# A change to a kernel

A Trainium2 kernel in Tile. Each change is traced through the code before it is run; then its result is given, and at the end why.

## The inputs

From the reference program:

~~~python
kernel_name = 'mk_gnn_resnorm_d1_gnn_r8_14d9f1'
_drawn_inputs = setup_inputs
def setup_inputs(seed: int=0):
    np.random.seed(seed)
    _w = jnp.asarray
    def _rec_inputs():
        import jax
        import jax.numpy as jnp
        _gk = jax.random.key(seed)
        x = -0.0006008 + 1.001 * jax.random.normal(jax.random.fold_in(_gk, 1), (6250, 256), jnp.float32)
        src = jax.random.randint(jax.random.fold_in(_gk, 2), (100000,), 0, 6250, jnp.int32)
        dst = jax.random.randint(jax.random.fold_in(_gk, 3), (100000,), 0, 6250, jnp.int32)
        _o = jnp.argsort(dst, stable=True)
        src = src[_o]
        dst = dst[_o]
        return (x, src, dst)
    x, src, dst = _rec_inputs()
    def _L0_gnn_setup():
        import jax, jax.numpy as jnp
        import numpy as np
        N_NODES = 1250
        N_EDGES = 40000
        D = 256
        key = jax.random.key(seed)
        k1, k2, k3, k4, k5 = jax.random.split(key, 5)
        x = jax.random.normal(k1, (N_NODES, D), dtype=jnp.float32)
        src = jax.random.randint(k2, (N_EDGES,), 0, N_NODES, dtype=jnp.int32)
        dst = jax.random.randint(k3, (N_EDGES,), 0, N_NODES, dtype=jnp.int32)
        s = 1.0 / np.sqrt(D)
        theta_w = jax.random.uniform(k4, (D, D), jnp.float32, -s, s)
        theta_b = jnp.zeros((D,), jnp.float32)
        phi_w = jax.random.uniform(k5, (D, D), jnp.float32, -s, s)
        phi_b = jnp.zeros((D,), jnp.float32)
        return {'x': x, 'src': src, 'dst': dst, 'theta_w': theta_w, 'theta_b': theta_b, 'phi_w': phi_w, 'phi_b': phi_b}
    _L0_gnn_all = _L0_gnn_setup()
    _L0_gnn_in = {k: v for k, v in _L0_gnn_all.items() if k in ('theta_w', 'theta_b', 'phi_w', 'phi_b')}
    del _L0_gnn_all
    return {'x': x, 'src': src, 'dst': dst, 'L0_gnn_theta_w': _L0_gnn_in['theta_w'], 'L0_gnn_theta_b': _L0_gnn_in['theta_b'], 'L0_gnn_phi_w': _L0_gnn_in['phi_w'], 'L0_gnn_phi_b': _L0_gnn_in['phi_b']}
def setup_inputs(seed=0):
    import zlib
    import numpy as np
    out = dict(_drawn_inputs(seed))
    spreads = {'L0_gnn_theta_b': (0.0, 0.1), 'L0_gnn_phi_b': (0.0, 0.1)}
    factors = {}
    for name, (base, spread) in spreads.items():
        noise = np.random.default_rng([zlib.crc32(name.encode()), seed]).standard_normal(out[name].shape)
        drawn = base * np.exp(spread * noise) if base else spread * noise
        out[name] = jnp.asarray(drawn.astype(out[name].dtype))
    for name, factor in factors.items():
        out[name] = (out[name] * factor).astype(out[name].dtype)
    return out
~~~

## The kernel

This version passes the check below. Parts that the changes do not touch are left out, as marked.

~~~python
from contextlib import ExitStack
import concourse.bass as bass
import concourse.tile as tile
from concourse import mybir
from concourse._compat import with_exitstack
FP = mybir.dt.float32
I32 = mybir.dt.int32
I16 = mybir.dt.int16
BF = mybir.dt.bfloat16
HF = mybir.dt.float16
FR = mybir.dt.float32r
AF = mybir.ActivationFunctionType
# ... lines 13 to 15 left out
DRAM = bass.MemoryType.DRAM
P = 128
BIG2 = 3.0e38
EPS = 1e-5
STEPS = 8
WORK_FIRST = 20.0
WORK_PER_HALF = 2.05
HALVES_AT_RUNS = 2
EARLY_SHARES = 12
RING = 6
# ... lines 26 to 32 stand in the diff
KB = 3
SLOT = 512
DVE_HOTS = 1
SPREAD = 0.97
CHOICE_R = 24
WORD = 1 << 13
# ... lines 39 to 43 left out
RUNS_BEHIND = 3
NODE_BITS = 6
ROWS_AT = 2
TERMS_AT = 4
X_AHEAD = 4
WANTS = 3
# ... lines 50 to 56 stand in the diff
SPREAD_AT = 2
# ... lines 58 to 64 stand in the diff
SCAN_FROM = 1 << 17
CARRY_GROUPS = 5
CARRY_AT = 9
FAR = 1000000.0
GENERAL_STEPS = 17
LOWEST = -1.0e30
# ... lines 71 to 150 left out
def general_path(tc, x, theta_w, pick, bias_terms, out, b_rows, src_list, dst_list, ident, n_edges):
    nc = tc.nc
    N, D = x.shape
    T = -(-n_edges // (P * GENERAL_STEPS)) * GENERAL_STEPS
# ... lines 155 to 158 left out
    KC = D // P
    x_main = x[: P * Q, :].rearrange("(p q) d -> p q d", q=Q)
    out_main = out[: P * Q, :].rearrange("(p q) d -> p q d", q=Q)
    with ExitStack() as ctx:
        const = ctx.enter_context(tc.tile_pool(name="g_const", bufs=1))
        dram = ctx.enter_context(tc.tile_pool(name="g_dram", bufs=1, space=DRAM))
        work = ctx.enter_context(tc.tile_pool(name="g_work", bufs=2))
        gathered = ctx.enter_context(tc.tile_pool(name="g_gathered", bufs=2))
        psum = ctx.enter_context(tc.tile_pool(name="g_psum", bufs=2, space=PSUM))
        ps_place = ctx.enter_context(tc.tile_pool(name="g_ps_place", bufs=1, space=PSUM))
        maxima = dram.tile([P * T, D], FP, name="g_maxima")
# ... lines 170 to 180 left out
        caps = const.tile([P, T], FP, name="g_caps")
        nc.vector.tensor_tensor(caps, chunk, ids[:, :T], op=ALU.is_equal)
        nc.vector.tensor_scalar(caps, caps, 0.5, BIG2, op0=ALU.subtract, op1=ALU.mult)
# ... lines 184 to 254 left out
        rows = work.tile([P, 2, P], FP, name="g_rows")
        for i, c in enumerate((chunk[:, T - 1 : T], chunk[:, 0:1])):
            ps = psum.tile([P, KC, P], FP, name="g_ps")
            nc.tensor.transpose(ps[:, 0, :], c.to_broadcast([P, P]), ident)
            nc.vector.tensor_copy(rows[:, i, :], ps[:, 0, :])
        nc.vector.memset(carry_caps, 0.0)
        for i in range(7):
            s = 1 << i
            nc.vector.tensor_tensor(carry_caps[:, i, : P - s], rows[:, 0, : P - s], rows[:, 0, s:], op=ALU.is_equal)
        nc.vector.tensor_tensor(carry_caps[:, 7, : P - 1], rows[:, 0, : P - 1], rows[:, 1, 1:], op=ALU.is_equal)
        nc.vector.tensor_scalar(carry_caps, carry_caps, 0.5, BIG2, op0=ALU.subtract, op1=ALU.mult)
        maxima_t = maxima.rearrange("(p t) d -> p t d", t=T)
        last = None
        for t0 in range(0, T, GENERAL_STEPS):
            g = gathered.tile([P, GENERAL_STEPS, D], FP, name="g_g")
            for i in range(GENERAL_STEPS):
                t = t0 + i
                nc.gpsimd.indirect_dma_start(
                    out=g[:, i, :],
                    out_offset=None,
                    in_=b_rows,
                    in_offset=bass.IndirectOffsetOnAxis(ap=src_i[:, t : t + 1], axis=0),
                )
            for i in range(GENERAL_STEPS):
                t = t0 + i
                if last is not None:
                    nc.vector.scalar_tensor_tensor(
                        g[:, i, :], last, caps[:, t : t + 1], g[:, i, :], op0=ALU.min, op1=ALU.max
                    )
                last = g[:, i, :]
            nc.sync.dma_start(maxima_t[:, t0 : t0 + GENERAL_STEPS, :], g)
        ps = psum.tile([P, KC, P], FP, name="g_ps")
        for k in range(KC):
            nc.tensor.transpose(ps[:, k, :], last[:, k * P : (k + 1) * P], ident)
# ... lines 289 to 291 left out
        def capped_tails(to, i, n):
            caps_i = carry_caps[:, i : i + 1, :n].to_broadcast([P, KC, n])
            nc.vector.tensor_tensor(to, tails[:, :, :n], caps_i, op=ALU.min)
# ... lines 295 to 351 left out
def inverse_root(nc, inv, var, root, step):
# ... lines 353 to 355 left out
    nc.vector.tensor_tensor(step, inv, inv, op=ALU.mult)
    nc.vector.tensor_tensor(step, step, var, op=ALU.mult)
    nc.vector.tensor_scalar(step, step, -0.5, 1.5, op0=ALU.mult, op1=ALU.add)
    nc.vector.tensor_tensor(inv, inv, step, op=ALU.mult)
@with_exitstack
def gnn_kernel(ctx: ExitStack, tc: tile.TileContext, x, src, dst, theta_w, theta_b, phi_w, phi_b, out):
    nc = tc.nc
    N, D = x.shape
    E = src.shape[0]
    T = -(-E // P)
    KC = D // P
    OWN = P * TILES
# ... lines 368 to 372 left out
    TR = TILES * R
# ... lines 374 to 376 left out
    CHUNKS = [(at, min(CW, OWN - at)) for at in range(0, OWN, CW)]
    EDGES = 1 << SORT_BITS
    NONE_1 = P * T1
    slot_code = lambda i: i + i // SLOT_ROWS * (SLOT - SLOT_ROWS)
    assert D == 2 * P and LEFT1 > 0 and OWN % 512 == 0 and TILES < 64 and P * T1 < E and WINDOW < E
    assert (P - 1) * T + 1 < E <= P * T and N < ID_MASK and P * T <= EDGES and E + 8 * P <= EDGES
# ... lines 383 to 389 stand in the diff
    ps_misc = body.enter_context(tc.tile_pool(name="ps_misc", bufs=2, space=PSUM))
# ... lines 391 to 404 stand in the diff
        return [LAST] + [(part, j, min(width, n - j)) for part, n in main for j in range(0, n, width)]
    def node_rows(t, part, j0, n):
        if (part, j0, n) == LAST:
            return t[P * Q1 : N1, :].rearrange("p (o d) -> p o d", o=1)
        base, tiles = (0, Q1) if part == 1 else (N1, TILES)
        return flat(t, (base + j0) * D, [[tiles * D, P], [D, n], [1, D]])
    def present(t, part, j0, n):
        return t[: LEFT1 if (part, j0, n) == LAST else P, :n, :]
    def iota(t, step, base, per_partition):
        return nc.gpsimd.iota(
            t,
            pattern=[[step, t.shape[1]]],
# ... lines 417 to 422 left out
        after = mybir.DependencyInfo(mybir.DependencyClass.NoSync, mybir.DependencyReason.DATA)
        tc.add_manual_dep(one.ins, name, after, reason=reason)
# ... lines 425 to 435 left out
    def gather(to, table, offsets, wait_for=None):
        one = nc.gpsimd.indirect_dma_start(
            out=to, out_offset=None, in_=table, in_offset=bass.IndirectOffsetOnAxis(ap=offsets, axis=0)
        )
        in_turn(one)
        if wait_for is not None:
            after = mybir.DependencyInfo(mybir.DependencyClass.Sync, mybir.DependencyReason.DATA)
            tc.add_manual_dep(one.ins, wait_for, after, reason="rows that are used")
        issued = latest[0]
        if paused[0]:
            in_turn(iota(pause, 1, 0, 0))
        return issued
    def hold(k):
        return used[-2] if held[0] and k % 2 == 0 else None
    def gather_run(to, table, offsets):
        n, total = to.shape[1], table.shape[0]
        indirect(to, flat(table, 0, [[total, 1], [1, total]]), bass.IndirectOffsetOnAxis(ap=offsets, axis=1))
    src_1 = const.tile([P, T1], I32, name="src_1")
    nc.sync.dma_start(src_1, flat(src, 0, [[T1, P], [1, T1]]))
    gathered = body.enter_context(tc.tile_pool(name="gathered", bufs=RING))
    groups = [(t0, min(STEPS, T1 - t0)) for t0 in range(0, T1, STEPS)]
    ring_tiles = {}
    def gather_group(i, table, a=0, b=STEPS):
        paused[0] = i >= PAUSED_FROM
        t0, n = groups[i]
        if i not in ring_tiles:
            ring_tiles[i] = gathered.tile([P, STEPS, D], FP, name="g")
        return [
            gather(ring_tiles[i][:, k, :], table, src_1[:, t0 + k : t0 + k + 1], hold(k)) for k in range(a, min(b, n))
# ... lines 465 to 484 left out
    in_turn(iota(starts, TILES, N1 - 1 + TILES, 0))
    in_turn(iota(first_node, 0, N1, TILES))
# ... lines 487 to 500 left out
    def add_up(per_partition, to):
        ps = misc()[0:1, 0:1]
        nc.tensor.matmul(ps, per_partition, ones, start=True, stop=True)
        nc.vector.tensor_copy(to, ps)
# ... lines 505 to 510 left out
    bad = const.tile([P, 10], FP, name="bad")
    descents = search.tile([P, T + 1], FP, name="descents")
    below = search.tile([P, T + 1], FP, name="below")
    n_descents = bad[:, 9:10]
# ... lines 515 to 521 left out
    index = tables.enter_context(tc.tile_pool(name="index", bufs=1, side="right"))
    dst_w = index.tile([P, WINDOW], I32, name="dst_w")
    src_w = index.tile([P, WINDOW], I32, name="src_w")
    search_product, window_found, windows_fetched = [None], [None], [None]
    kept_stored, b_stored = [None], [None]
    def search_edges():
# ... lines 528 to 530 left out
        nc.vector.tensor_scalar(last_node, first_node, TILES - 1.0, None, op0=ALU.add)
# ... lines 532 to 535 left out
        one = nc.vector.tensor_tensor(descents, dst_i[:, : T + 1], dst_i[:, 1:], op=ALU.is_gt)
# ... lines 537 to 546 left out
        nc.vector.tensor_scalar(counts[:, 0:1], end, -float(WINDOW), 0.0, op0=ALU.add, op1=ALU.max)
        one = nc.vector.tensor_scalar(window, counts[:, 0:1], float(E - WINDOW), None, op0=ALU.min)
        nc.vector.tensor_scalar(bad[:, 0:1], end, float(WINDOW), None, op0=ALU.is_lt)
        window_found[0] = one.ins.name
        gather_run(dst_w, dst, window)
        gather_run(src_w, src, window)
# ... lines 553 to 556 left out
    one = nc.vector.tensor_copy(ids_1[:, : T1 + 2], dst_1)
# ... lines 558 to 560 left out
    start, chunk, after = ids_1[:, T1 + 2 :], ids_1[:, 1 : T1 + 1], ids_1[:, T1 + 1 : T1 + 2]
    caps_1 = const.tile([P, T1], FP, name="caps_1")
    nc.vector.tensor_tensor(caps_1, chunk, ids_1[:, :T1], op=ALU.is_equal)
    nc.vector.tensor_scalar(caps_1, caps_1, 0.5, BIG2, op0=ALU.subtract, op1=ALU.mult)
    last = {1: None, 2: None}
    latest_part = [None]
    latest_product = [None]
    list_done = [None]
    ahead_of_run = [None]
# ... lines 570 to 583 stand in the diff
                if part == 1 and k == 0 and ahead_of_run[0] is not None:
                    behind_in_order(one, ahead_of_run[0], "choice and list ahead of the first part")
                if pinned[0] and latest_part[0] is not None:
# ... lines 587 to 596 stand in the diff
    work = body.enter_context(tc.tile_pool(name="work", bufs=2))
    slots = body.enter_context(tc.tile_pool(name="slots", bufs=2))
    weights = const.tile([P, KC, D], FP, name="weights")
    bias_terms = const.tile([P, D], FR, name="bias_terms")
    pick = const.tile([P, P], FR, name="pick")
    with (
        tc.tile_pool(name="prep", bufs=1) as prep,
        tc.tile_pool(name="x_in", bufs=X_AHEAD) as x_in,
        tc.tile_pool(name="b_out", bufs=2) as b_out,
        tc.tile_pool(name="ps_t", bufs=3, space=PSUM) as ps_t,
        tc.tile_pool(name="ps_b", bufs=3, space=PSUM) as ps_b,
    ):
# ... lines 609 to 622 left out
        def pads():
# ... lines 624 to 626 left out
            nc.sync.dma_start(maxima_2[0:1, :], lowest_row)
            list_pads = prep.tile([3, OWN_LIST], I32, name="list_pads")
            nc.gpsimd.memset(list_pads, PAD_WORD)
            nc.sync.dma_start(flat(list_words, 0, [[OWN_LIST, 1], [1, OWN_LIST]]), list_pads[:1, :])
            nc.sync.dma_start(flat(list_words, (P + 1) * OWN_LIST, [[OWN_LIST, 3], [1, OWN_LIST]]), list_pads)
        turned = []
        def x_transposed(rows):
            w = rows.shape[1]
            ps = ps_t.tile([P, 2, KC, P], FP, name="ps_xt")
            for h in range(w):
                for k in range(KC):
                    one = nc.tensor.transpose(ps[:, h, k, :], rows[:, h, k * P : (k + 1) * P], ident)
# ... lines 639 to 643 left out
        def b_of(to, rows, kept=None):
            n = rows.shape[1]
            x_t = x_transposed(rows)
# ... lines 647 to 654 left out
            nc.scalar.copy(to, ps[:, :n, :])
        for number, share in enumerate(shares(4)):
# ... lines 657 to 669 left out
            b_stored[0] = nc.scalar.dma_start(node_rows(b_rows, *share), present(b_sb, *share)).ins.name
        codes_behind = turned[-2]
        for q in range(0, STEPS, 2):
            rows = ring_tiles[0][:, q : q + 2, :]
            b_of(rows, rows)
# ... lines 675 to 691 left out
    nc.vector.tensor_scalar(
        bad[:, 2:3], after, float(N1), ident[:, P - 1 :], op0=ALU.is_lt, op1=ALU.mult
# ... lines 694 to 700 left out
    place_2 = const.tile([P, TILES], I32, name="place_2")
# ... lines 702 to 706 left out
        one = nc.vector.tensor_scalar(hot, cols, low[:, j : j + 1], None, op0=ALU.is_ge)
# ... lines 708 to 711 left out
        one = nc.tensor.matmul(pp[:, : T1 + 2], hot, ids_1[:, 1:], start=True, stop=True)
# ... lines 713 to 721 left out
    def last_or_none(to, last_place, has, none):
        nc.vector.scalar_tensor_tensor(last_place, last_place, float(-none), has, op0=ALU.add, op1=ALU.mult)
        nc.vector.tensor_scalar(last_place, last_place, float(none), float(none), op0=ALU.add, op1=ALU.min)
        nc.vector.tensor_scalar(to, last_place, 0.0, None, op0=ALU.max)
    def places_1():
        has = work.tile([P, NT1], FP, name="has_1")
        nc.vector.tensor_tensor(has, signs[:, 0, :], signs[:, 1, :], op=ALU.is_gt)
# ... lines 729 to 732 left out
    def chunk_heads():
        scratch = work.tile([P, T1], FP, name="scratch", bufs=1)
        n_head = work.tile([P, 1], FP, name="n_head")
        one = nc.vector.tensor_scalar(
            scratch, chunk, chunk[:, 0:1], None, op0=ALU.is_equal, op1=ALU.add, accum_out=n_head
        )
# ... lines 739 to 742 left out
        rows = work.tile([P, 2, P], FP, name="capped", bufs=1)
        for i, c in enumerate((chunk[:, T1 - 1 : T1], chunk[:, 0:1])):
            ps = misc()[:, :P]
            nc.tensor.transpose(ps, c.to_broadcast([P, P]), ident)
            nc.vector.tensor_copy(rows[:, i, :], ps)
        nc.vector.memset(carry_caps, 0.0)
        for i in range(2):
            nc.vector.tensor_tensor(carry_caps[:, i, 1:], rows[:, 0, : P - 1], rows[:, i, 1:], op=ALU.is_equal)
        nc.vector.tensor_scalar(carry_caps, carry_caps, 0.5, BIG2, op0=ALU.subtract, op1=ALU.mult)
    def tails_1():
        tails = work.tile([P, KC, P], FP, name="tails", bufs=1)
        ps = misc().rearrange("p (a n) -> p a n", n=P)
        for k in range(KC):
            nc.tensor.transpose(ps[:, k, :], last[1][:, k * P : (k + 1) * P], ident)
# ... lines 757 to 759 left out
        caps = carry_caps[:, 1:2, 1:].to_broadcast([P, KC, P - 1])
# ... lines 761 to 774 left out
        one = nc.vector.tensor_tensor(heads, heads, carried, op=ALU.max)
# ... lines 776 to 801 left out
        nc.vector.tensor_scalar(to, to, MAGIC, MAGIC, op0=ALU.add, op1=ALU.subtract)
    def fill_table():
# ... lines 804 to 808 left out
        nc.vector.tensor_scalar(local, dst_w, first_node, 0.5, op0=ALU.subtract, op1=ALU.add)
# ... lines 810 to 823 left out
        nc.scalar.activation(source, src_w, AF.Identity, bias=constants[:, 1:2], scale=1.0)
# ... lines 825 to 829 left out
        for i in reversed(range(TABLE_BITS)):
            step = 1 << i
# ... lines 832 to 870 left out
    def least(k, level):
# ... lines 872 to 875 left out
        to, a, b = (
# ... lines 877 to 882 left out
        nc.vector.tensor_tensor(to, a, b, op=ALU.min)
# ... lines 884 to 886 left out
        one = nc.vector.tensor_tensor(unused[:, all_ranks], unused[:, all_ranks], of_batch[k][0][:, i, :], op=ALU.mult)
# ... lines 888 to 905 left out
        for to, of in ((first, slice(0, 1)), (kept[:, 1:n], slice(1, n))) if k == 0 else ((kept[:, :n], slice(0, n)),):
# ... lines 907 to 909 left out
    def wanted(s0):
        n = min(BATCH_S, NS - s0) * TILES
        ps = misc()
        one = nc.tensor.transpose(ps[:n, :P], chosen[:, s0 : s0 + n // TILES, :].rearrange("p s j -> p (s j)"), ident)
        if s0 == 0:
            behind_in_order(one, codes_behind, "B ahead of the first codes")
        rows = slots.tile([BATCH_S * TILES, P], HF, name="rows")
        nc.scalar.copy(rows[:n], ps[:n, :P])
        to = flat(chosen_rows, s0 * OWN, [[P, n], [1, P]])
        if s0 == 0:
            in_turn(nc.gpsimd.dma_start(to, rows[:n]))
        else:
            nc.sync.dma_start(to, rows[:n])
# ... lines 923 to 925 left out
    def slot_terms(s):
# ... lines 927 to 930 left out
        if whole:
            pieces.append((raw[:, :whole, :], flat(b_rows, first * D, [[D, P], [P * D, whole], [1, D]])))
        if left < SLOT_ROWS:
            pieces.append((raw[rest : rest + 1, whole, :], maxima_2[0:1, :]))
        even = rest // 16 * 16
        for a, b in ((0, even), (even, rest)):
            if b > a:
                pieces.append((raw[a:b, whole, :], flat(b_rows, (first + whole * P + a) * D, [[D, b - a], [1, D]])))
        for to, rows in pieces:
            one = nc.sync.dma_start(to, rows)
            if s == 0:
                behind_in_order(one, x_loaded, "x ahead of a slot's rows")
            elif s == 1:
                behind_in_order(one, kept_stored[0], "transposed x ahead of a slot's rows")
# ... lines 945 to 950 left out
        one = nc.vector.tensor_tensor(terms[:, 1, :n], raw[:, :n], terms[:, 0, :n].bitcast(FP), op=ALU.subtract)
# ... lines 952 to 959 left out
        for part in parts[at : at + 1 + narrow(at + 1)]:
            load_codes(*part)
    def slot_halves(s, c):
# ... lines 963 to 977 left out
        for h in range(KC):
# ... lines 979 to 994 left out
            to = acc[:, h, begin : begin + wide_of]
            if s == 0:
                nc.scalar.copy(to, ps)
            else:
                one = nc.vector.tensor_tensor(to, to, ps, op=ALU.max)
                latest_part[0] = one.ins.name
                if list_done[0] is not None:
                    behind_in_order(one, list_done[0], "list ahead of the last slot")
# ... lines 1003 to 1035 left out
    caps_2 = const.tile([P, LIST], FP, name="caps_2")
    list_src = const.tile([P, LIST_CHUNK], I32, name="list_src")
    n_list = const.tile([P, 1], FP, name="n_list")
    up_to = const.tile([P, TILES + 1], FP, name="up_to")
    ends = const.tile([P, 4], FP, name="ends")
    before = const.tile([P, 1], FP, name="before")
    run_start = const.tile([P, 3], I32, name="run_start")
    carry_at = const.tile([P, 1], I32, name="carry_at")
    def sums_of_lists():
        tri, counts = (src_w.bitcast(FP)[:, i * P : (i + 1) * P] for i in range(2))
# ... lines 1046 to 1050 left out
        one = nc.tensor.matmul(ps[:, :P], counts, tri, start=True, stop=True)
# ... lines 1052 to 1054 left out
    def list_chunks(ps):
        upper_end, scratch, up = (src_w.bitcast(FP)[:, i * P : (i + 1) * P] for i in range(2, 5))
        nc.vector.tensor_copy(upper_end, ps[:, :P])
        nc.vector.tensor_tensor(before, ps[:, P : P + 1], n_list, op=ALU.subtract)
        chunk_0 = work.tile([P, 1], FP, name="chunk_0", bufs=1)
        iota(chunk_0, 0, -BACK, LIST_CHUNK)
        number = work.tile([P, 3], FP, name="number", bufs=1)
        at_edge = chunk_0
        for i in range(3):
            nc.vector.tensor_scalar(
                scratch, upper_end, at_edge, None, op0=ALU.is_le, op1=ALU.add, accum_out=number[:, i : i + 1]
            )
            if i == 0:
                nc.vector.tensor_tensor(up, scratch, upper_end, op=ALU.mult)
                nc.vector.tensor_reduce(ends[:, 0:1], up, AX.X, ALU.max)
            nc.vector.scalar_tensor_tensor(up, scratch, FAR, upper_end, op0=ALU.mult, op1=ALU.add)
            nc.vector.tensor_reduce(ends[:, i + 1 : i + 2], up, AX.X, ALU.min)
            at_edge = ends[:, i + 1 : i + 2]
        nc.vector.tensor_scalar(ends, ends, chunk_0, 512.0, op0=ALU.subtract, op1=ALU.min)
        nc.vector.scalar_tensor_tensor(number, number, float(OWN_LIST), ends[:, :3], op0=ALU.mult, op1=ALU.subtract)
        nc.vector.tensor_scalar(
            run_start, number, float(OWN_LIST), float((P + 2) * OWN_LIST), op0=ALU.add, op1=ALU.min
# ... lines 1077 to 1083 stand in the diff
        behind_in_order(one, used[-1], "VectorE's order")
        place_f = work.tile([P, TILES], FP, name="place_f", bufs=1)
        one = nc.vector.tensor_scalar(place_f, up_to[:, 1:], before, -1.0, op0=ALU.add, op1=ALU.add)
        behind_in_order(one, used[-1], "VectorE's order")
        chunk_of = work.tile([P, TILES], FP, name="chunk_of", bufs=1)
        floor_of(chunk_of, place_f, LIST_CHUNK)
        nc.vector.tensor_scalar(place_f, up_to[:, :TILES], before, None, op0=ALU.add)
        nc.vector.scalar_tensor_tensor(
            place_f, chunk_of, -float(LIST_CHUNK), place_f, op0=ALU.mult, op1=ALU.add
        )
        step = work.tile([P, TILES], I32, name="step", bufs=1)
        group = work.tile([P, TILES], I32, name="group", bufs=1)
        nc.vector.tensor_scalar(
            group, place_f, -float(BACK), None, op0=ALU.is_lt, op1=ALU.add, accum_out=bad[:, 6:7]
        )
        apart = work.tile([P, TILES], FP, name="apart", bufs=1)
        nc.vector.tensor_scalar(apart, place_f, 0.0, float(1 - STEPS), op0=ALU.is_lt, op1=ALU.mult)
        nc.vector.tensor_scalar(apart, apart, float(STEPS), None, op0=ALU.add)
# ... lines 1102 to 1112 stand in the diff
        nc.vector.scalar_tensor_tensor(
            empty.rearrange(by_node, r=R), of_nodes(padded), float(SLOT * NS), of_nodes(unused), op0=ALU.is_ge, op1=ALU.is_ge
        )
        nc.vector.tensor_tensor_scan(before_it, empty, before_it, float(SCAN_FROM), ALU.add, ALU.add)
        end_of_scan = SCAN_FROM + TR + TILES / scaled
        nc.vector.tensor_scalar(n_list, before_it[:, TR - 1 :], -1.0, end_of_scan, op0=ALU.mult, op1=ALU.add)
        sums = sums_of_lists()
        nc.vector.memset(up_to[:, 0:1], 0.0)
        node_ends = lambda row: row.rearrange(by_node, r=R)[:, :, R - 1]
# ... lines 1122 to 1126 left out
        nc.vector.tensor_scalar(bad[:, 3:4], n_list, float(OWN_LIST), None, op0=ALU.is_gt)
# ... lines 1128 to 1134 left out
        for i in range((TR - 1).bit_length()):
            shift = 1 << i
            n = TR - shift if shift < 512 else OWN_LIST
# ... lines 1138 to 1140 left out
            if shift == 512:
                far = slice(3 * shift, TR)
                behind = slice(2 * shift, TR - shift)
# ... lines 1144 to 1150 left out
        done = done[:, :OWN_LIST]
        owner = work.tile([P, 1], I32, name="owner", bufs=1)
        nc.gpsimd.iota(owner, pattern=[[0, 1]], base=0, channel_multiplier=1 << 20)
        one = nc.vector.scalar_tensor_tensor(
            done, done, (1 << 20) - 1, owner.to_broadcast([P, OWN_LIST]), op0=ALU.bitwise_and, op1=ALU.bitwise_or
        )
        ahead_of_run[0] = one.ins.name
        nc.sync.dma_start(flat(list_words, OWN_LIST, [[OWN_LIST, P], [1, OWN_LIST]]), done)
        yield
# ... lines 1160 to 1166 stand in the diff
        for i, to in enumerate((second, third)):
            nc.vector.tensor_scalar(mask, edge, ends[:, i + 1 : i + 2], None, op0=ALU.is_ge)
            one = nc.vector.copy_predicated(list_edges, mask, to)
            if i == 0:
                behind_in_order(one, latest_run[0], "runs that are there")
        nc.vector.tensor_scalar(list_src, list_edges[:, BACK:], WORD - 1, None, op0=ALU.bitwise_and)
        nc.vector.tensor_scalar(list_src, list_src, N - 1, None, op0=ALU.min)
        list_node = list_edges
        nc.vector.tensor_scalar(list_node, list_edges, 14, (1 << 13) - 1, op0=ALU.logical_shift_right, op1=ALU.bitwise_and)
        nodes = edge
        nc.vector.tensor_copy(nodes, list_node)
        caps = caps_2[:, : LIST_CHUNK - 1]
        nc.vector.tensor_tensor(caps, nodes[:, BACK : n_run - 1], nodes[:, BACK + 1 :], op=ALU.is_equal)
        nc.vector.tensor_scalar(caps, caps, 0.5, BIG2, op0=ALU.subtract, op1=ALU.mult)
        yield
    def list_carry():
        nodes = wide[:, : BACK + LIST_CHUNK]
        same = work.tile([P, BACK], FP, name="same_node", bufs=1)
        n_same = work.tile([P, 3], FP, name="n_same", bufs=1)
        nc.vector.tensor_scalar(
            same, nodes[:, :BACK], nodes[:, BACK : BACK + 1], None, op0=ALU.is_equal, op1=ALU.add, accum_out=n_same[:, 0:1]
        )
        step = work.tile([P, 1], I32, name="carry_step", bufs=1)
        group = work.tile([P, 1], I32, name="carry_group", bufs=1)
# ... lines 1191 to 1197 stand in the diff
        nc.vector.tensor_tensor(n_same[:, 1:2], n_same[:, 1:2], chunk_1, op=ALU.add)
        nc.vector.tensor_scalar(n_same[:, 2:3], n_same[:, 0:1], 0.0, None, op0=ALU.is_gt)
        nc.vector.tensor_tensor(n_same[:, 1:2], n_same[:, 1:2], n_same[:, 2:3], op=ALU.mult)
        nc.vector.tensor_scalar(carry_at, n_same[:, 1:2], 0.0, None, op0=ALU.max)
# ... lines 1202 to 1211 stand in the diff
    def load_ahead(i):
        if i < X_TILES_AHEAD:
            x_f = x_ring.tile([P, STEPS, D], FP, name="x_f")
            share = 2, i * STEPS, STEPS
            nc.sync.dma_start(present(x_f, *share), node_rows(x, *share))
            x_ahead.append(x_f)
        if i < KEPT_AHEAD:
            kept_ahead.append(load_kept(i * 4)[0])
    def load_kept(j):
        tile_of = kept_ring.tile([P, 4 * KC, P], FP, name="kept")
        rows = x_columns[:, j * KC * P : (j + 4) * KC * P]
        return tile_of, nc.sync.dma_start(tile_of, rows.rearrange("p (j n) -> p j n", n=P))
    def rows_of(part, j0, n, ps_tile):
        share = part, j0, n
        at = j0 % STEPS if part == 2 else 0
        if at == 0:
            if part == 2 and x_ahead:
                x_tiles[part] = x_ahead.pop(0)
            else:
                x_tiles[part] = x_ring.tile([P, STEPS, D], FP, name="x_f")
            rows = x_ring.tile([P, STEPS, D], FP, name="x_f") if part == 1 else gathered.tile([P, STEPS, D], FP, name="g")
            m_tiles[part] = rows
# ... lines 1234 to 1236 left out
        if part == 1 or j0 // STEPS >= X_TILES_AHEAD:
# ... lines 1238 to 1241 left out
        maxima, places = (maxima_1, place_1) if part == 1 else (maxima_2, place_2)
        for k in range(n):
            gather(m[:, k, :], maxima, places[:, j0 + k : j0 + k + 1])
        totals = work.tile([P, STEPS], FP, name="totals", bufs=4)
        def piece(k):
            w = min(2, n - k)
            if part == 2:
# ... lines 1249 to 1251 left out
                elif j % 4 == 0:
                    x_tiles[0], one = load_kept(j)
                    behind_in_order(one, latest_codes[0], "chosen codes ahead of the final rows")
# ... lines 1255 to 1288 left out
    def normalise(part, j0, n, x_f, totals):
        shared = part == 2 and j0 >= TILES - 2 * STEPS
        r = work.tile([P, 5, STEPS], FP, name="r", bufs=4)
        mean, var, root, inv, step = (r[:, k, :n] for k in range(5))
        if part == 2 and j0 + n == TILES:
# ... lines 1294 to 1298 left out
            inverse_root(nc, inv, moments[:, :n, 1], root, step)
# ... lines 1300 to 1314 left out
        inverse_root(nc, inv, var, root, step)
# ... lines 1316 to 1330 left out
    class Shares:
        def __init__(self, ps_tile):
            self.ps_tile, self.begun, self.norms = ps_tile, None, []
        def step(self):
# ... lines 1335 to 1344 left out
        def add(self, *share, between=lambda: None):
            pieces, norm = rows_of(*share, self.ps_tile)
            for i, piece in enumerate(pieces):
                next(piece)
                self.step()
                self.begun = piece, norm if i == len(pieces) - 1 else None
                between()
        def finish(self):
            while self.begun is not None or self.norms:
                self.step()
# ... lines 1355 to 1361 left out
    assert len(parts) == NS * len(CHUNKS) and SPREAD_FROM + len(CHUNKS) < NS and blocks_in(NS - 1) == 1
# ... lines 1363 to 1384 left out
    def run_group():
# ... lines 1386 to 1388 left out
        if i + RING < len(groups) - GROUPS_BEHIND_RUNS:
            gathers_of[i + RING] = gather_group(i + RING, b_rows)
        work_done(3.4)
    fill_table()
    for i in range(BATCH_S):
        rows_of_slot(0, i)
    least(0, 0)
    for k, (s0, _) in enumerate(batches):
        choice(k)
        if k == 0:
# ... lines 1399 to 1403 left out
            for i in range(1, RING):
                gathers_of[i] = gather_group(i, b_rows)
# ... lines 1406 to 1408 left out
    for i in range(BATCH_S):
        taken(len(batches) - 1, i)
    run_group()
    assert len(groups) - RING <= RUNS_AHEAD and RUNS_AHEAD + RUNS_BEHIND == len(groups)
    for i, _ in enumerate(list_pieces()):
# ... lines 1414 to 1422 left out
        elif i in (13, 14):
# ... lines 1424 to 1427 left out
            if i == 14:
                dve_hots[0] = DVE_HOTS
                for j in range(len(groups) - GROUPS_BEHIND_RUNS, len(groups)):
                    gathers_of[j] = gather_group(j, b_rows)
# ... lines 1432 to 1434 left out
    x_ring = body.enter_context(tc.tile_pool(name="x_ring", bufs=X_RING, side="right"))
# ... lines 1436 to 1449 left out
    def biases():
        rows = x_ring.tile([P, STEPS, D], FP, name="x_f")
        for i, b in enumerate((theta_b, phi_b)):
            nc.sync.dma_start(rows[:, i, :], flat(b, 0, [[0, P], [1, D]]))
        bias, rest, high_part = rows[:, 2, :], rows[:, 3, :], rows[:, 4, :].bitcast(FR)
        one = nc.vector.tensor_add(bias, rows[:, 0, :], rows[:, 1, :])
        behind_in_order(one, used[-1], "VectorE's order")
        nc.vector.tensor_copy(high_part, bias)
        nc.vector.tensor_tensor(rest, bias, high_part.bitcast(FP), op=ALU.subtract)
        nc.vector.tensor_scalar(bias, high_part.bitcast(FP), ident[:, 0:1], None, op0=ALU.mult)
        nc.vector.scalar_tensor_tensor(bias_terms, rest, ident[:, 1:2], bias, op0=ALU.mult, op1=ALU.add)
        pick_one = rows[:, 5, 0:1]
        one = nc.vector.tensor_add(pick_one, ident[:, 0:1], ident[:, 1:2])
        behind_in_order(one, used[-1], "VectorE's order")
        nc.vector.tensor_copy(pick, pick_one.to_broadcast([P, P]))
    early_shares = first_shares()
    lists, steps_1 = [], [0]
    def list_steps(i, k):
        if i >= 0:
# ... lines 1469 to 1475 stand in the diff
            fetch_half()
    assert AHEAD_FROM + X_TILES_AHEAD < LIST_GROUPS and len(runs_left) == RUNS_BEHIND and RUNS_BEHIND + 1 + NT1 < EARLY_SHARES
    for i in range(LIST_GROUPS):
        if i == len(runs_left):
            chunk_heads()
# ... lines 1481 to 1489 left out
        if i == CARRY_AT:
            carry_row = gather_carry()
        g = gathered.tile([P, STEPS, D], FP, name="g")
        lists.append(g)
        for k in range(0, STEPS, 2):
            list_steps(i - LEAD, k)
            gather_2(g, i * STEPS, k, min(k + 2, LIST_CHUNK - i * STEPS))
# ... lines 1497 to 1499 left out
            halves_until((i - LEAD) * STEPS + k + 2)
# ... lines 1501 to 1504 left out
        if i == LIST_GROUPS - 4:
            list_places()
            n_bad = const.tile([P, 1], FP, name="n_bad")
            one = nc.vector.tensor_reduce(n_bad, bad, AX.X, ALU.add)
            behind_in_order(one, used[-1], "VectorE's order")
            add_up(n_bad, flags)
        if i >= EARLY_SHARES:
            next(early_shares, None)
        if i >= AHEAD_FROM:
            load_ahead(i - AHEAD_FROM)
    next(heads, None)
# ... lines 1516 to 1522 stand in the diff
    left = LIST - (LIST_GROUPS - 1) * STEPS
    run(2, lists[-1], left, caps_2, (LIST_GROUPS - 1) * STEPS, carried_2t, (), carry_row)
    list_done[0] = latest_run[0]
    for _ in range(HALVES_AT_ONCE):
        fetch_half()
    for _ in early_shares:
        pass
    widths = [STEPS] * 3 + [4, 4, 4, 4, 2, 2]
    assert sum(widths) == TILES
    last_shares = [(2, sum(widths[:i]), n) for i, n in enumerate(widths)]
    assert CW == STEPS * P and all(j // STEPS == (j + n - 1) // STEPS for _, j, n in last_shares)
# ... lines 1534 to 1551 left out
    assert not parts and begun[0] is None
# ... lines 1553 to 1556 left out
    with tc.If(n_over > 0):
        with (
            tc.tile_pool(name="sort", bufs=1) as sort,
            tc.tile_pool(name="ps_sort", bufs=2, space=PSUM) as ps_sort,
        ):
            sort_edges(nc, sort, ps_sort, src, dst, src_list, dst_list, ident)
        general_path(tc, x, theta_w, pick, bias_terms, out, b_rows, src_list, dst_list, ident, E)
# ... lines 1564 to 1581 left out
~~~

## The check

Each version is built for the chip and then run in the instruction-level simulator with its race detector on. The run must end, and the outputs must be finite and agree with the reference within bounds. A version can fail by a data race, a semaphore race, a deadlock, NaN or inf, wrong values, a read of memory that it has not written, or a refusal by the build. The simulator fills memory that was never written with NaN and refuses most reads of bytes that still belong to an earlier tile. Tile gives a tile its slot at its first write; tiles of one tag take their slots in the order in which the code first writes them, while other ready work may be reordered; a deadlock over slots is found when the kernel is built. The race detector takes semaphore waits and drains, with what follows from them, as order. Queue order serves between TensorE's matmuls and transposes, except in the row-tile case below; on another engine it does not order a compute instruction's write after an earlier compute instruction's read, whatever the distance. It also counts as data races, when nothing orders them, two engines on one PSUM bank and 32-partition quadrant, reads included; two matmuls from different row tiles of one tiling mode into one bank and quadrant; and two Pool instructions in which different Q7 cores both read or both write the same 16 partitions, the cores being counted from each operand's start partition. A wait on an engine's compute instruction covers its earlier compute instructions. Most reads of SBUF or PSUM bytes last written under another tensor's name are refused, padding included.

## Change 1, to the kernel above

~~~diff
--- before.py
+++ after.py
@@ -26,7 +26,7 @@
 FIRST_STEPS = 80
 EARLY_STEPS = 6
 TILES = 44
-LIST = 257
+LIST = 265
 WINDOW = 872
 R = 36
 ROWS = 127
@@ -50,7 +50,7 @@
 X_RING = 4
 X_TILES_AHEAD = 4
 KEPT_AHEAD = 3
-AHEAD_FROM = 28
+AHEAD_FROM = 29
 LAST_CHUNKS = 5
 HALVES_AT_ONCE = 6
 SPREAD_FROM = 9
@@ -58,7 +58,9 @@
 LEAD = 2
 STEPS_BITS = 3
 OWN_LIST = 316
-LIST_CHUNK = 256
+LIST_CHUNK = 264
+LIST_ROWS = 124
+STORE_ROWS = 112
 LIST_GROUPS = (LIST + STEPS - 1) // STEPS
 BACK = 34
 PAD_WORD = 63 << 14
@@ -383,7 +385,7 @@
     assert SLOT * NS <= slot_code(WORD - 1) < 1 << 15 and N < WORD and WORD << TABLE_BITS == 1 << 23 and SLOT == 1 << SLOT_BITS and P == 1 << P_BITS and SLOT_ROWS < SLOT and KB == 3 and ROWS == P - 1 and WINDOW <= 8 * P and OWN_LIST * P < 1 << 20
     BATCH_S = 2
     assert TILES + 1 < 1 << NODE_BITS and SCAN_FROM << NODE_BITS == 1 << 23
-    assert STEPS == 1 << STEPS_BITS and 3 * BATCH_S * CHOICE_R * TILES // 2 + TR <= 6 * WINDOW and LIST_CHUNK + 1 == LIST and LIST_CHUNK % STEPS == 0 and 3 * (BACK + LIST_CHUNK) <= WINDOW and BACK == R - 2 and CARRY_GROUPS * STEPS >= BACK and BACK + LIST_CHUNK <= OWN_LIST and R == 36 and CHOICE_R == 24 and OWN_LIST <= 512 and 1536 < TR <= 1536 + OWN_LIST
+    assert STEPS == 1 << STEPS_BITS and 3 * BATCH_S * CHOICE_R * TILES // 2 + TR <= 6 * WINDOW and LIST_CHUNK + 1 == LIST and LIST_CHUNK % STEPS == 0 and 2 * (BACK + LIST_CHUNK) <= WINDOW and BACK == R - 2 and CARRY_GROUPS * STEPS >= BACK and BACK + LIST_CHUNK <= OWN_LIST and R == 36 and CHOICE_R == 24 and OWN_LIST <= 512 and 1536 < TR <= 1536 + OWN_LIST
     const = ctx.enter_context(tc.tile_pool(name="const", bufs=1))
     dram = ctx.enter_context(tc.tile_pool(name="dram", bufs=1, space=DRAM))
     body = ctx.enter_context(ExitStack())
@@ -391,14 +393,14 @@
     b_rows = dram.tile([N, D], FP, name="b_rows")
     x_columns = dram.tile([P, TILES * KC * P], FP, name="x_columns")
     maxima_1 = dram.tile([P * T1 + 1, D], FP, name="maxima_1")
-    maxima_2 = dram.tile([P * LIST + 1, D], FP, name="maxima_2")
+    maxima_2 = dram.tile([LIST_ROWS * LIST + 1, D], FP, name="maxima_2")
     src_list = dram.tile([EDGES], I32, name="src_list")
     dst_list = dram.tile([EDGES], I32, name="dst_list")
     list_words = dram.tile([(P + 4) * OWN_LIST], I32, name="list_words")
     chosen_rows = dram.tile([NS, OWN], HF, name="chosen_rows")
     maxima_1t = maxima_1[: P * T1, :].rearrange("(p t) d -> p t d", t=T1)
-    maxima_2t = maxima_2[1 : 1 + P * LIST_CHUNK, :].rearrange("(g p t) d -> g p t d", p=P, t=STEPS)
-    carried_2t = maxima_2[1 + P * LIST_CHUNK :, :].rearrange("(p o) d -> p o d", o=1)
+    maxima_2t = maxima_2[1 : 1 + LIST_ROWS * LIST_CHUNK, :].rearrange("(g p t) d -> g p t d", p=LIST_ROWS, t=STEPS)
+    carried_2t = maxima_2[1 + LIST_ROWS * LIST_CHUNK :, :].rearrange("(p o) d -> p o d", o=1)
     LAST = (1, Q1, 1)
     def shares(width):
         main = ((1, Q1), (2, TILES))
@@ -570,14 +572,15 @@
     latest_run = [None]
     pinned = [False]
     def run_steps(part, g, ks, caps, t0, gathers=(), carry_row=None):
+        rows = P if part == 1 else LIST_ROWS
         for k in ks:
             t = t0 + k if part == 1 else LIST_CHUNK - 1 - t0 - k
             if last[part] is not None:
                 if t < 0:
-                    one = nc.vector.tensor_tensor(g[:, k, :], last[part], carry_row, op=ALU.max)
+                    one = nc.vector.tensor_tensor(g[:rows, k, :], last[part], carry_row[:rows], op=ALU.max)
                 else:
                     one = nc.vector.scalar_tensor_tensor(
-                        g[:, k, :], last[part], caps[:, t : t + 1], g[:, k, :], op0=ALU.min, op1=ALU.max
+                        g[:rows, k, :], last[part], caps[:rows, t : t + 1], g[:rows, k, :], op0=ALU.min, op1=ALU.max
                     )
                 if k < len(gathers):
                     behind_in_order(one, gathers[k], "rows that are there")
@@ -587,10 +590,11 @@
                     behind_in_order(one, latest_part[0], "VectorE's order")
                 used.append(one.ins.name)
                 latest_run[0] = one.ins.name
-            last[part] = g[:, k, :]
+            last[part] = g[:rows, k, :]
     def run(part, g, n, caps, t0, to, gathers=(), carry_row=None):
         run_steps(part, g, range(n), caps, t0, gathers, carry_row)
-        nc.sync.dma_start(to, g[:, :n, :])
+        rows = P if part == 1 else LIST_ROWS
+        nc.sync.dma_start(to[:rows], g[:rows, :n, :])
     def run_1(i, gathers=()):
         t0, n = groups[i]
         run(1, ring_tiles[i], n, caps_1, t0, maxima_1t[:, t0 : t0 + n, :], gathers)
@@ -1077,7 +1081,7 @@
         )
         nc.vector.tensor_scalar(bad[:, 5:6], over, 0.5 - WINDOW, None, op0=ALU.is_gt)
         nc.vector.tensor_scalar(bad[:, 7:8], ends[:, 3:4], float(BACK + LIST_CHUNK), None, op0=ALU.is_lt)
-        nc.vector.tensor_scalar(bad[:, 8:9], upper_end[:, P - 1 :], float(P * LIST_CHUNK), None, op0=ALU.is_gt)
+        nc.vector.tensor_scalar(bad[:, 8:9], upper_end[:, P - 1 :], float(LIST_ROWS * LIST_CHUNK), None, op0=ALU.is_gt)
     def list_places():
         has = work.tile([P, TILES], FP, name="has", bufs=1)
         one = nc.vector.tensor_tensor(has, up_to[:, 1:], up_to[:, :TILES], op=ALU.is_gt)
@@ -1102,11 +1106,11 @@
         nc.vector.tensor_scalar(place_f, place_f, -1.0, -1.0, op0=ALU.max, op1=ALU.mult)
         nc.vector.tensor_scalar(step, place_f, float(LIST_CHUNK - 1), 0.0, op0=ALU.add, op1=ALU.max)
         nc.vector.tensor_scalar(group, step, STEPS_BITS, None, op0=ALU.logical_shift_right)
-        nc.vector.scalar_tensor_tensor(place_f, group, float((P - 1) * STEPS), step, op0=ALU.mult, op1=ALU.add)
+        nc.vector.scalar_tensor_tensor(place_f, group, float((LIST_ROWS - 1) * STEPS), step, op0=ALU.mult, op1=ALU.add)
         nc.vector.tensor_tensor(chunk_of, chunk_of, apart, op=ALU.mult)
         nc.vector.scalar_tensor_tensor(place_f, chunk_of, 1.0, place_f, op0=ALU.add, op1=ALU.add)
         nc.vector.tensor_tensor(place_f, place_f, has, op=ALU.mult)
-        nc.vector.tensor_scalar(place_2, place_f, float(P * LIST), None, op0=ALU.min)
+        nc.vector.tensor_scalar(place_2, place_f, float(LIST_ROWS * LIST), None, op0=ALU.min)
     def list_pieces():
         empty, before_it = work_1, work_2
         of_nodes = lambda flags: flags.rearrange("p (r j) -> p j r", r=R)
@@ -1160,7 +1164,8 @@
         n_run = BACK + LIST_CHUNK
         edge, mask = wide[:, :n_run], moves[:, :n_run]
         iota(edge, 1, 0, 0)
-        list_edges, second, third = (dst_w[:, i * n_run : (i + 1) * n_run] for i in range(3))
+        list_edges, second = (dst_w[:, i * n_run : (i + 1) * n_run] for i in range(2))
+        third = src_w[:, :n_run]
         for i, to in enumerate((list_edges, second, third)):
             gather_run(to, list_words, run_start[:, i : i + 1])
         yield
@@ -1191,7 +1196,7 @@
         nc.vector.tensor_scalar(step, n_same[:, 0:1], -1.0, 0.0, op0=ALU.add, op1=ALU.max)
         nc.vector.tensor_scalar(group, step, STEPS_BITS, None, op0=ALU.logical_shift_right)
         nc.vector.scalar_tensor_tensor(
-            n_same[:, 1:2], group, float((P - 1) * STEPS), step, op0=ALU.mult, op1=ALU.add
+            n_same[:, 1:2], group, float((LIST_ROWS - 1) * STEPS), step, op0=ALU.mult, op1=ALU.add
         )
         chunk_1 = work.tile([P, 1], FP, name="chunk_1", bufs=1)
         iota(chunk_1, 0, 1 - STEPS, STEPS)
@@ -1202,10 +1207,10 @@
     def gather_2(g, t0, a, b):
         for k in range(a, b):
             t = LIST_CHUNK - 1 - t0 - k
-            gather(g[:, k, :], b_rows, list_src[:, t : t + 1], hold(k))
+            gather(g[:LIST_ROWS, k, :], b_rows, list_src[:LIST_ROWS, t : t + 1], hold(k))
     def gather_carry():
         carry_row = work.tile([P, D], FP, name="heads", bufs=1)
-        gather(carry_row, maxima_2[: 1 + CARRY_GROUPS * STEPS * P, :], carry_at)
+        gather(carry_row[:LIST_ROWS], maxima_2[: 1 + CARRY_GROUPS * STEPS * LIST_ROWS, :], carry_at[:LIST_ROWS])
         return carry_row
     x_tiles, m_tiles = {}, {}
     x_ahead, kept_ahead = [], []
@@ -1469,7 +1474,8 @@
             run_steps(2, lists[i], range(k, k + 2), caps_2, i * STEPS)
     def list_store(i):
         if i >= 0:
-            nc.sync.dma_start(maxima_2t[i], lists[i])
+            for a, b in ((0, STORE_ROWS), (STORE_ROWS, LIST_ROWS)):
+                nc.sync.dma_start(maxima_2t[i, a:b], lists[i][a:b])
     def halves_until(steps):
         done = (max(steps, 0) + steps_1[0]) / (SPREAD * (LIST_CHUNK + len(runs_left) * STEPS))
         while halves_left[0] > max(2 * LAST_CHUNKS, 2 * LAST_CHUNKS + halves_ahead * (1.0 - done)):
@@ -1516,7 +1522,8 @@
     for i in range(LIST_GROUPS - LEAD, LIST_GROUPS - 1):
         for k in range(0, STEPS, 2):
             list_steps(i, k)
-            nc.sync.dma_start(maxima_2t[i, :, k : k + 2, :], lists[i][:, k : k + 2, :])
+            for a, b in ((0, STORE_ROWS), (STORE_ROWS, LIST_ROWS)):
+                nc.sync.dma_start(maxima_2t[i, a:b, k : k + 2, :], lists[i][a:b, k : k + 2, :])
             halves_until(i * STEPS + k + 2)
             if i == LIST_GROUPS - 2 and k < STEPS - 2:
                 fetch_half()
~~~

### Trace

1. The hunks, in order.
- `LIST` 257→265: width of `caps_2`, `LIST_GROUPS` 33→34.
- `AHEAD_FROM` 28→29.
- `LIST_CHUNK` 256→264, new `LIST_ROWS = 124`, `STORE_ROWS = 112`.
- Assert: `3 *` becomes `2 * (BACK + LIST_CHUNK) <= WINDOW`.
- DRAM `maxima_2`, views `maxima_2t`, `carried_2t`: 124 rows per group.
- `run_steps`, `run`: part 2 works on `[:124]` of tag `g`, `caps`, `carry_row`.
- `bad[:, 8:9]`: limit 32768→32736.
- `list_places`: group stride and clamp.
- `third` moves from `dst_w` to `src_w[:, :n_run]`.
- `list_carry`: group stride.
- `gather_2`, `gather_carry`: 124 partitions.
- `list_store` and tail stores: split at 112.

2. Asserts. `LIST_GROUPS = (265+7)//8 = 34`. 264+1 = 265; 264 % 8 = 0; 2·298 = 596 ≤ 872; 298 ≤ 316; 29+4 = 33 < 34. All hold. `list_src` grows by 32 bytes per partition and `caps_2` by 32; too small for a space sum.

3. Layout of `maxima_2`. Rows: 124·265+1 = 32861. Row 0 is `lowest_row`. `maxima_2t` covers rows 1..32736, 33 groups × 124 × 8. `carried_2t` covers 32737..32860, 124 rows. The row of (g, p, t) is 1 + 992g + 8p + t.
In `list_places`, `group·123·8 + step` = 984g + 8g + t = 992g + t, plus `chunk_of·8` and 1. This matches.
Carried case: `place_f < 0` gives `apart` = 1, `step` = 263+1 = 264, group 33, 33·984+264 = 32736, plus chunk + 1 = 32737 + chunk, which is `carried_2t[chunk]`. The clamp 32860 is the last row, so the gather stays in bounds. `floor_of` takes `LIST_CHUNK` as an argument and its body is mostly left out.

4. Capacity. Does the list still fit? 124·264 = 32736 against 32768 before. Chunks 124..127 start at edge 32736 or later, so they hold nothing unless `bad[:, 8:9]` is set, and that flag leads through `add_up(n_bad, flags)` towards `general_path`. A longer chunk still spans three runs or raises `bad[:, 7:8]`. Values are guarded either way.

5. Main loop. i = 0..33. `gather_2(g, i*8, k, min(k+2, 264 - i*8))`: i = 0, k = 0 reads t = 263, 262; i = 16 reads t = 135..128; i = 32 reads t = 7..0; i = 33 has b = 0 and gathers nothing. The tail loop `range(32, 33)` runs group 32 and stores it in pairs. `left` = 265−264 = 1; `run` has t = 263−264 = −1, so `g[:124, 0, :]` = max(`last`, `carry_row[:124]`), stored to `carried_2t[:124]`. `caps_2[:, :263]` is written; t = 263 is the first step, skipped since `last[2]` is None, so the highest cap read is 262. The calls of `list_store` are left out. `load_ahead` runs for 0..4, as before (28..32 then, 29..33 now).

6. Partitions 124..127 of tag `g`. Does anything read them? The gathers write `[:124]`, `run_steps` reads `[:124]`, `last[2]` is `g[:124, k, :]`, and the stores read 0:112 and 112:124. `carry_row` is written and read on `[:124]`. No printed line reads the four stale partitions. The VectorE operands all start at partition 0. The piece from partition 112 is a DMA, and `slot_terms` already issues DMAs from such starts, while the 124 indirect offsets start at partition 0 like their destination. The two stores write disjoint DRAM rows.

7. Carry. `carry_at` = 992g + t + (1 − 8 + 8p), the row of chunk p−1 at step t: 1 + 992g + 8(p−1) + t, correct. `n_same` ≤ 34 gives step ≤ 33, group ≤ 4. The table is rows 0..4960 (1 + 5·8·124 = 4961). The largest index for p = 123 is 992·4 + 1 + 1 + 976 = 4946, inside. Groups 0..4 are run with `LEAD = 2` well before `CARRY_AT = 9`, an unchanged relation.

8. `third = src_w[:, :298]`, bytes 0..1191 per partition, written by the third `gather_run`. Who else uses these bytes? `tri` (0:128), `counts` (128:256) in `sums_of_lists`; `upper_end` (256:384) in `list_chunks`, overlapping on 256:298; the `src_w` read in `fill_table`. All are views of one tile under one name, so no foreign-name read arises, and Tile tracks the write-after-read. The width 298 fits in 872.

9. Order of that write. The gather reads `run_start[:, 2:3]`, written on VectorE in `list_chunks`. That write follows `tensor_copy(upper_end, ps[:, :P])`, which waits on the matmul that reads `counts` and `tri`. So these readers are complete through the data chain. The readers of `upper_end` before `run_start` feed `number` and `ends`, which feed `run_start`.

10. One reader comes later: `tensor_scalar(bad[:, 8:9], upper_end[:, P - 1 :], ...)`, written after `run_start`. It reads column 256+127 = 383, outside 0:298. Even without an order the bytes differ, so the limit test sees the true total. Is `list_chunks` traced before the gathers? The gathers in the passing version need `run_start`, whose only printed writer is there; the call itself is among the left-out lines.

11. Is `tri` needed again? `sums_of_lists` is called once in the printed part of `list_pieces`. `list_places` uses `before`, `up_to`, both `const` tiles. Then `copy_predicated(list_edges, mask, third)` reads all 298 columns that the gather wrote, int32 against int32 as before. `list_edges` is `dst_w[:, 0:298]`, `second` is 298:596, inside 872. `edge` and `mask` take 298 columns of `wide` and `moves`, whose shapes are left out; `done[:, :OWN_LIST]` and the assert 298 ≤ 316 are the printed bound.

12. Bounds of the runs. `run_start` ≤ 130·316 = 41080; plus 298 = 41378 ≤ 132·316 = 41712. Pads cover row 0 and rows 129..131, `done` rows 1..128, so every word read is written. The lowest start while each list fits in `OWN_LIST`: `number` = 0, `ends[0]` = 0 + 34 for p = 0, giving 316 − 34 = 282 ≥ 0.

13. Pool neighbours. The three `gather_run` transfers are DMAs into disjoint bytes, two of `dst_w` and one of `src_w`. No compute instruction is added on GpSimd. No wait is removed.

14. Slots. Tag `g` has `RING = 6` slots and gains one more tile in the same pattern: each list group is released after its run and store, two groups behind. The last tile is first written by `run`, after group 32's steps, as with the earlier last group. No new cycle appears. Final gathers read rows named by `place_2`: row 0 when `has` = 0, otherwise rows of chunks below 124, all stored.

15. Weighing. No fault follows from the printed lines. The riskiest new access is the gather into `src_w[:, :n_run]`, which overlaps `tri`, `counts` and part of `upper_end`. It is closed by its offsets `run_start[:, i : i + 1]`, which depend on those readers, and by the late read `upper_end[:, P - 1 :]` lying at column 383. The remaining doubt lies in left-out lines: `floor_of` with 264, and the widths of `wide` and `moves`. The forecast is a pass.

Verdict before the run: it passes the check (chance of passing: 82 in 100).

### Result

The version passed the check. It also gave the right result on a Trainium2 chip.

## Why change 1 passed

A near version read memory that it had not written, or went out of bounds:

~~~text
RuntimeError: Attempt to read data for sbuf tensor g_2275 (id: 260) accessed memory that's potentially conflicting with
  - g_893 (line 463, id: 137)
~~~

From that version to this one (the hunks that bear on the fault; 6 others are left out):

~~~diff
--- before.py
+++ after.py
@@ -572,12 +573,13 @@
     pinned = [False]
     def run_steps(part, g, ks, caps, t0, gathers=(), carry_row=None):
+        rows = P if part == 1 else LIST_ROWS
         for k in ks:
             t = t0 + k if part == 1 else LIST_CHUNK - 1 - t0 - k
             if last[part] is not None:
                 if t < 0:
-                    one = nc.vector.tensor_tensor(g[:, k, :], last[part], carry_row, op=ALU.max)
+                    one = nc.vector.tensor_tensor(g[:rows, k, :], last[part], carry_row[:rows], op=ALU.max)
                 else:
                     one = nc.vector.scalar_tensor_tensor(
-                        g[:, k, :], last[part], caps[:, t : t + 1], g[:, k, :], op0=ALU.min, op1=ALU.max
+                        g[:rows, k, :], last[part], caps[:rows, t : t + 1], g[:rows, k, :], op0=ALU.min, op1=ALU.max
                     )
                 if k < len(gathers):
@@ -589,8 +591,9 @@
                 used.append(one.ins.name)
                 latest_run[0] = one.ins.name
-            last[part] = g[:, k, :]
+            last[part] = g[:rows, k, :]
     def run(part, g, n, caps, t0, to, gathers=(), carry_row=None):
         run_steps(part, g, range(n), caps, t0, gathers, carry_row)
-        nc.sync.dma_start(to, g[:, :n, :])
+        rows = P if part == 1 else LIST_ROWS
+        nc.sync.dma_start(to[:rows], g[:rows, :n, :])
     def run_1(i, gathers=()):
         t0, n = groups[i]
@@ -1472,5 +1475,6 @@
     def list_store(i):
         if i >= 0:
-            nc.sync.dma_start(maxima_2t[i], lists[i])
+            for a, b in ((0, STORE_ROWS), (STORE_ROWS, LIST_ROWS)):
+                nc.sync.dma_start(maxima_2t[i, a:b], lists[i][a:b])
     def halves_until(steps):
         done = (max(steps, 0) + steps_1[0]) / (SPREAD * (LIST_CHUNK + len(runs_left) * STEPS))
@@ -1519,5 +1523,6 @@
         for k in range(0, STEPS, 2):
             list_steps(i, k)
-            nc.sync.dma_start(maxima_2t[i, :, k : k + 2, :], lists[i][:, k : k + 2, :])
+            for a, b in ((0, STORE_ROWS), (STORE_ROWS, LIST_ROWS)):
+                nc.sync.dma_start(maxima_2t[i, a:b, k : k + 2, :], lists[i][a:b, k : k + 2, :])
             halves_until(i * STEPS + k + 2)
             if i == LIST_GROUPS - 2 and k < STEPS - 2:
~~~

The weak place is partitions 124..127 of the list tiles named `g`. `gather_2` writes only `g[:LIST_ROWS, k, :]`, in slots that earlier `g` tiles filled on all 128 partitions, so four partitions keep old bytes. The deciding rule comes from the check and the message, not from a skill page: most reads of bytes that still belong to an earlier tile are refused.

`rows = P if part == 1 else LIST_ROWS` keeps it right. It limits both VectorE forms in `run_steps`, `last[part] = g[:rows, k, :]` and the store in `run`. The other stores read `lists[i][a:b]` over 0:112 and 112:124.

No hunk shown as bearing on the fault changes `gather_2`, so the near version had the same narrowed gather, but it still read `g[:, k, :]` and stored `lists[i]` whole. Its message matches: a read of `g_2275` conflicts with `g_893`, likely a `gather_group` tile that held the slot before. The message does not name the reading instruction. It is likely the first `scalar_tensor_tensor` of part 2, since a group's steps precede its store.

The original kernel has the same full-width reads; there `gather(g[:, k, :], ...)` wrote all 128 partitions first. The near version on a chip is not run.

The trace in hindsight. The forecast was right. Step 6 decided it: it matched the `[:124]` gathers against each printed reader of `g` and `carry_row`. Step 15 ranked the gather into `src_w[:, :n_run]` as riskiest, while the near version failed on the partitions of step 6.

Some steps rested on left-out lines: 3 (`floor_of`), 5 and 14 (the calls of `list_store`), 9 and 10 (the rest of `sums_of_lists`, the call of `list_chunks`), 11 (`wide`, `moves`). Step 6 argued the DMA start at partition 112 from the passing code. The pass and the chip run settle these for the test's inputs.

To carry over. When a gather into a reused pool tile is narrowed to fewer partitions, list every reader of that tile (in-place steps, saved views such as `last[part]`, stores) and check that each is narrowed to the same partitions.
